# A change to a kernel

A Trainium2 kernel in raw Bass. Each change is traced through the code before it is run; then its result is given, and at the end why.

## The inputs

From the reference program:

~~~python
kernel_name = 'mk_hybrid_d1_jaxref_r4_7b71c8'
~~~

The reference program's inputs, by name, type and shape:

~~~text
L0_attn_a_x: float32 [8, 512, 256]
L0_attn_a_qkv_w: float32 [768, 256]
L0_attn_a_qkv_b: float32 [768]
L0_attn_a_out_w: float32 [256, 256]
L0_attn_a_out_b: float32 [256]
L0_attn_b_Wq: float32 [256, 256]
L0_attn_b_Wk: float32 [256, 256]
L0_attn_b_Wv: float32 [256, 256]
L0_attn_b_Wo: float32 [256, 256]
L0_ffn_Wq: float32 [256, 256]
L0_ffn_routers: float32 [255, 256]
L0_ffn_leaf_keys: float32 [256, 256]
L0_ffn_leaf_values: float32 [256, 256]
L0_ffn_Wout_w: float32 [256, 256]
L0_ffn_Wout_b: float32 [256]
~~~

## The kernel

This version passes the check below. Parts that the changes do not touch are left out, as marked.

~~~python
from contextlib import ExitStack
import numpy as np
import concourse.bass as bass
from concourse import mybir
F32 = mybir.dt.float32
BF16 = mybir.dt.bfloat16
ALU = mybir.AluOpType
ACT = mybir.ActivationFunctionType
AX_X = mybir.AxisListType.X
P = 128
BATCH, T, D = 8, 512, 256
HEADS = 16
DH = D // HEADS
PAIRS = DH // 2
TILES = T // P
KC = D // P
LEVELS = 8
LEAVES = 2 ** LEVELS
NODES = LEAVES - 1
EPS = 1e-5
THETA = 10000.0
SCALE = float(DH) ** -0.5
MASKED = -1e30
DMA = 16
GROUP = 4
GROUPS = HEADS // GROUP
COLS = 32
BLOCKS = P // COLS
VALUE = DH + 1
# ... lines 30 to 32 left out
SPLIT_ROWS = SPLITS * DH
SHIFT_ROW = SPLIT_ROWS
STACK_ROWS = SPLIT_ROWS + 1
STEPS = GROUPS * TILES
SLOTS = STEPS * GROUP
GROUP_SLOTS = SLOTS // GROUPS
LEAD = 28
CATCH_UP = 8
SHIFT_LAG = 2
MIX_LAG = 8
OUT_LAG = MIX_LAG + 1
TURN_LAG = MIX_LAG + 5
RING = 4
SCORE_BANKS = 3
# ... lines 47 to 53 stand in the diff
    ("turn_block", 0, (30,), 31), ("turn_block", 1, (31,), 32),
    ("gates", 0, (35, 37), 38), ("gates", 1, (38, 39), 40),
    ("leaves", 0, (), 42), ("leaves", 1, (), 43), ("leaves", 2, (), 44), ("leaves", 3, (), 45), ("leaves", 4, (), 46),
    ("turn_leaves", 0, (49,), 50), ("turn_leaves", 1, (53,), 54),
# ... lines 58 to 64 stand in the diff
    ("heads_k", 0, (1, 2), 3), ("heads_k", 1, (3, 5), 6), ("heads_q", 0, (6, 7), 8), ("heads_q", 1, (10, 11), 12),
# ... lines 66 to 75 stand in the diff
    ("rotate_k", 0, (), 10), ("rotate_k", 1, (), 11), ("high_k", 0, (), 11), ("high_k", 1, (), 12),
    ("products_q", 0, (), 12), ("products_q", 1, (), 12), ("products_q", 2, (), 14), ("products_q", 3, (), 14),
    ("rest_k", 0, (), 12), ("rest_k", 1, (), 13), ("middle_k", 0, (), 13), ("middle_k", 1, (), 14),
    ("low_k", 0, (), 16), ("low_k", 1, (), 16), ("rotate_q", 0, (), 18), ("rotate_q", 1, (), 19),
    ("high_q", 0, (), 19), ("high_q", 1, (), 20), ("rest_q", 0, (), 20), ("rest_q", 1, (), 21),
    ("middle_q", 0, (), 21), ("middle_q", 1, (), 22), ("low_q", 0, (), 22), ("low_q", 1, (), 23),
)
PREPARE_FIRST = (
    ("moments", 0, 0), ("spread", 0, 0), ("normalize", 0, 0), ("normalize", 1, 0), ("moments", 1, 0), ("spread", 1, 0),
    ("normalize", 2, 0), ("normalize", 3, 0), ("load_second", 0, 0), ("turn_normed", 0, 0), ("turn_normed", 1, 0),
    ("heads_k", 0, 0), ("high_k", 0, 0), ("heads_q", 0, 0), ("high_q", 0, 0), ("rest_k", 0, 0), ("rest_q", 0, 0),
    ("middle_k", 0, 0), ("middle_q", 0, 0), ("low_k", 0, 0), ("low_q", 0, 0),
    ("centre", 0, 0), ("moments", 0, 1), ("moments", 1, 1), ("spread", 0, 1),
    ("heads_k", 1, 0), ("high_k", 1, 0), ("heads_q", 1, 0), ("high_q", 1, 0), ("rest_k", 1, 0), ("rest_q", 1, 0),
    ("middle_k", 1, 0), ("middle_q", 1, 0), ("low_k", 1, 0),
    ("normalize", 0, 1), ("normalize", 1, 1), ("normalize", 2, 1), ("normalize", 3, 1), ("low_q", 1, 0),
    ("fold", 0, 0), ("values", 0, 0), ("values", 1, 0),
)
PREPARE_SECOND = (
    ("turn_normed", 0, (-26,), -25), ("turn_normed", 1, (-25,), -24), ("heads_k", 0, (-23, -21), -20),
    ("heads_k", 1, (-19, -17), -16), ("heads_q", 0, (-15, -13), -12), ("heads_q", 1, (-10, -9), -9),
    ("values", 0, (-9, -9), -9),
)
SECOND_STEPS = {(step, i) for step, i, m in PREPARE_FIRST if m == 1} | {work[:2] for work in PREPARE_SECOND}
FINISH_LAST = (
    ("turn_attended", 0), ("turn_attended", 1), ("project_out", 0), ("project_out", 1), ("moments", 0), ("spread", 0),
    ("turn_block", 0), ("moments", 1), ("spread", 1), ("turn_block", 1), ("gates", 0), ("gates", 1),
    ("leaves", 0), ("leaves", 1), ("leaves", 2), ("leaves", 3), ("leaves", 4),
    ("leaves", 5), ("leaves", 6), ("leaves", 7), ("leaves", 8), ("leaves", 9),
# ... lines 105 to 111 stand in the diff
    "scores_full", "max_done", "shift_row", "shift_sent0", "shift_sent1", "keyed_full",
    "exp_done", "causal_done", "mixed_done", "out_ready", "out_turned", "inverse_done", "attended",
    "moments_done", "spread_done", "variance", "rstd", "scaled", "normed", "turned_full", "turned", "added_full",
    "x_ready", "biased", "gates_full", "gates", "level_done", "heads_full", "raw_ready", "product_done",
    "rotated", "high", "rest", "middle", "low", "values_full", "values_ready", "stacked0", "stacked1",
    "x_loaded", "x_again", "spilled", "stored",
)
def causal(n):
    return n >= PHASES - AHEAD or (n >= AHEAD and n % 2 == AHEAD % 2)
def element(n):
    if n >= PHASES - AHEAD:
        return n - PHASES + BATCH
    return n if n < AHEAD else (n - AHEAD) // 2 + (0 if causal(n) else AHEAD)
def alone(n):
    return n < 0 or n >= PHASES
def tiles(i, n):
    return range(2 * i, 2 * i + 2) if alone(n) else range(TILES)
def head_of(n, g, j):
    return (HEADS // 2) * (g % 2) + 2 * j + g // 2 if n == 0 else GROUP * g + j
def first_call(step, i, m):
    return step, i, m, -1 if m == 0 else 0
def prepare_work(m):
    for step, i, slots, slot in PREPARE_CAUSAL if causal(m) else PREPARE_PLAIN:
# ... lines 135 to 140 stand in the diff
        for slots, slot, step, i in prepare_work(m):
            if 0 <= slot + SLOTS * (m - 1 - n) < SLOTS:
                yield tuple(at % SLOTS for at in slots), slot % SLOTS, step, i, m
def schedule(n):
    due = {}
    for _, slot, step, i, m in sorted(work_of(n), key=lambda w: w[1]):
        due.setdefault(slot, []).append((step, i, m))
    return due
def matmul_schedule(n):
    due = {}
    for slots, _, step, i, m in sorted(work_of(n), key=lambda w: w[1]):
        for part, slot in enumerate(slots):
            due.setdefault(slot, []).append((step, i, m, part))
# ... lines 154 to 158 left out
def score_unit(n, slot):
    n, unit = n + (slot + LEAD) // SLOTS, (slot + LEAD) % SLOTS
# ... lines 161 to 163 left out
def units_since(n, unit):
    before = [(p, u) for p in (n - 1, n) for u in range(SLOTS) if (p, u) < (n, unit)]
    return next(i for i, (p, u) in enumerate(reversed(before)) if score_bank(p, u) == score_bank(n, unit))
def shift_due(n, unit):
    return unit % 16 == SHIFT_LAG and 16 < n * SLOTS + unit < PHASES * SLOTS + 16
# ... lines 169 to 172 left out
def work_banks():
    uses = [first_call(step, i, m) for step, i, m in PREPARE_FIRST if step in BANK_STEPS]
    uses += [(step, i, 1, 0) for step, i, _, _ in sorted(PREPARE_SECOND, key=lambda w: w[2][0])]
    for n in range(PHASES + 1):
        for slot in range(-LEAD if n == 0 else 0, SLOTS if n < PHASES else 0):
            if slot >= 0:
                if out_due(n, slot) is not None:
                    uses.append(("turn_out", n, slot))
                uses += [(step, i, m, n) for step, i, m, part in matmul_schedule(n).get(slot, ()) if part == 0]
    uses.append(("turn_out", PHASES, 0))
    uses += [(step, i, PHASES - 1, PHASES) for step, i in FINISH_LAST if step in BANK_STEPS]
    return {use: at % 2 for at, use in enumerate(uses)}
class Count:
    def __init__(self):
        self.n = dict.fromkeys(EVENTS, 0)
        self.last_read = {}
    def add(self, event, times=1):
        self.n[event] += times
    def some(self, event, back=0):
        return self.n[event] > back
    def of(self, event, back=0):
        return self.n[event] - back
    def next(self, event):
        self.add(event)
        return self.of(event)
def build(nc, x, w, out):
    with ExitStack() as ctx:
        def sb(name, shape, dt=F32):
            return ctx.enter_context(nc.sbuf_tensor(name, shape, dt))
        def bank(name, shape):
            return ctx.enter_context(nc.psum_tensor(name, shape, F32))
        def sem(name):
            return ctx.enter_context(nc.semaphore(name))
        weights = {k: sb(k, [P, KC, D]) for k in ("a_q", "a_k", "a_v", "a_o", "b_q", "b_k", "b_v", "b_o")}
# ... lines 207 to 213 stand in the diff
        mask_b = sb("mask_b", [P, T], BF16)
        minus_half = sb("minus_half", [P, TILES])
        x_in = sb("x_in", [P, TILES, D])
        x_again = sb("x_again", [P, TILES, D])
        x_plain = sb("x_plain", [P, TILES, D])
        spill = nc.dram_tensor("spill", (BATCH, T, D), F32, kind="Internal").ap()
        x_causal = sb("x_causal", [P, TILES, D])
        q_stack = [sb(f"q_stack{s}", [P, HEADS, T], BF16) for s in range(2)]
        k_stack = [sb(f"k_stack{s}", [P, HEADS, T], BF16) for s in range(2)]
# ... lines 223 to 228 stand in the diff
        parts = {k: [sb(f"{k}_part{i}", [P, 2, T], BF16) for i in range(3)] for k in "qk"}
        scratch = sb("scratch", [P, 5, 1024])
        probs = [sb(f"probs{i}", [P, GROUP, T]) for i in range(RING)]
        out_raw = [sb(f"out_raw{i}", [P, T]) for i in range(2)]
        neg_max = [sb(f"neg_max{i}", [P, COLS], BF16) for i in range(2)]
        shift_rows = [sb(f"shift_rows{i}", [P, COLS], BF16) for i in range(2)]
        inverse = sb("inverse", [P, TILES, GROUP])
        moments = sb("moments", [P, TILES, 6])
        spread = {k: sb(f"spread_{k}", [P, TILES, 2]) for k in ("heads", "block")}
        variance = {k: sb(f"variance_{k}", [P, TILES]) for k in ("heads", "block")}
        rstd = {k: sb(f"rstd_{k}", [P, TILES]) for k in ("heads", "block")}
        offset = sb("offset", [P, TILES])
        router_mean = sb("router_mean", [P, KC])
# ... lines 242 to 245 left out
        def staged(i, n):
            room = (x_plain, x_causal)[i // 2][:, 2 * (i % 2):2 * (i % 2) + 2, :].rearrange("p t n -> p (t n)")
            return room[:, 0:KC * n].rearrange("p (k n) -> p k n", k=KC)
# ... lines 249 to 252 left out
        def rest_of(which, m):
            return halves_of(1) if which == "q" and not causal(m) else halves_of(4)
# ... lines 255 to 259 left out
        def by_tile(bank):
            return bank[:, :].rearrange("p (t n) -> p t n", t=2)
        def by_head(bank):
            return bank[:, :].rearrange("p (q j c) -> p q j c", q=TILES, j=GROUP)
        on = {name: sem(name) for name in EVENTS}
        first_loaded = sem("first_loaded")
        fold_loaded = sem("fold_loaded")
        rest_loaded = sem("rest_loaded")
        zeroed = sem("zeroed")
        constants = sem("constants")
        ones_made = sem("ones_made")
# ... lines 271 to 283 stand in the diff
            if name in weights:
                dst, src = weights[name][:, :, :], by_rows(w[name])
            elif name in head_bias:
# ... lines 287 to 292 stand in the diff
                dst, src = (cosine if name == "cosine" else sine)[:, :], w[name]
            else:
                at = FOLD.index(name)
                dst, src = staged(at, w[name].shape[1]), by_rows(w[name])
            eng.dma_start(dst, src).then_inc(loaded, DMA)
        def program(core, steps, opening, lead, closing):
            def phase(n):
                due = schedule(n)
                for slot in range(SLOTS):
                    core(n, slot)
                    for step, i, m in due.get(slot, ()):
# ... lines 304 to 309 left out
            for slot in range(-LEAD, -CATCH_UP):
                lead(0, slot)
                for step, i, _, at in PREPARE_SECOND:
                    if at == slot and step in steps:
# ... lines 314 to 320 left out
        def norm_of(m, n):
            return "heads" if n < m else "block"
        def stream(m, n):
            if n < m:
                return x_in
            return x_causal if causal(m) else x_plain
        def source(m):
            return spill if causal(m) else x
        @block.sync
        def _(sp):
# ... lines 331 to 333 left out
            def load_x(m):
# ... lines 335 to 337 left out
                if causal(m):
                    sp.wait_ge(on["spilled"], count.of("spilled") * DMA)
                    sp.nop(nofuse=True)
                sp.dma_start(x_in[:, :, :], one(source(m), element(m))).then_inc(on["x_loaded"], DMA)
            def load_again(m):
# ... lines 343 to 345 left out
                sp.dma_start(x_again[:, :, :], one(source(m), element(m))).then_inc(on["x_again"], DMA)
            def send_shift(n, slot):
# ... lines 348 to 351 left out
                sp.wait_ge(on["shift_row"], count.next("shift_row"))
# ... lines 353 to 356 left out
                for b in range(BLOCKS):
                    sp.dma_start(row[:, :, b, :], shift_rows[g % 2][COLS * b:COLS * b + GROUP * TILES, :])\
                      .then_inc(sent, DMA)
            def stack_half(which, part, c):
                held = on["stacked0"] if c == 0 else half_stacked
                heads = slice(HEADS // 2 * c, HEADS // 2 * (c + 1))
                for r, holds in enumerate(QUERY_PARTS if which == "q" else KEY_PARTS):
                    if holds == part:
                        sp.dma_start((q_stack if which == "q" else k_stack)[0][r:SPLIT_ROWS:SPLITS, heads, :],
                                     parts[which][part][:, c, :]).then_inc(held, DMA)
            def stack(m, which, part):
                dst = (q_stack if which == "q" else k_stack)[m % 2]
                held = on["stacked0"] if m % 2 == 0 else on["stacked1"]
                for r, holds in enumerate(QUERY_PARTS if which == "q" else KEY_PARTS):
                    if holds == part and causal(m):
                        for c in range(2):
                            rows = slice(r + SPLITS * PAIRS * c, r + SPLITS * PAIRS * (c + 1), SPLITS)
                            sp.dma_start(dst[rows, :, :], parts[which][part][:, c, :]).then_inc(held, DMA)
                    elif holds == part:
                        sp.dma_start(dst[r:SPLIT_ROWS:SPLITS, :, :], parts[which][part][:, :, :]).then_inc(held, DMA)
# ... lines 377 to 427 left out
            def project_out(m, i, n, bank):
                count.add("x_ready")
            def mix(m, i, n, bank):
                count.add("x_ready")
                if i == 1 and not causal(m):
                    sp.wait_ge(on["x_ready"], count.of("x_ready"))
                    sp.nop(nofuse=True)
                    sp.dma_start(one(spill, element(m)), x_plain[:, :, :]).then_inc(on["spilled"], DMA)
                    count.add("spilled")
                if causal(m) and (i == 1 or alone(n)):
# ... lines 438 to 440 left out
                    sp.dma_start(one(out, element(m))[:, some[0]:some[-1] + 1, :],
                                 x_causal[:, some[0]:some[-1] + 1, :]).then_inc(on["stored"], DMA)
# ... lines 443 to 451 left out
            sp.sem_inc(on["stored"], DMA)
            count.add("stored")
            sp.sem_inc(on["spilled"], DMA)
            count.add("spilled")
            load_x(0)
            for name in FIRST:
                load_weight(sp, name, first_loaded)
            for name in FOLD:
                load_weight(sp, name, fold_loaded)
            program(core, dict(high_k=stack_high("k"), middle_k=stack_middle("k"),
                                          low_k=stack_low("k"), high_q=stack_high("q"),
                                          middle_q=stack_middle("q"), low_q=stack_low("q"),
                                          normalize=normalize, project_out=project_out, mix=mix,
                                          load_second=load_second), opening, send_shift, closing)
            sp.wait_ge(on["stored"], count.of("stored") * DMA)
        @block.gpsimd
        def _(pool):
# ... lines 469 to 474 left out
            for s in range(2):
                pool.memset(v_flat[s][:, TILES * HEADS * VALUE:], 0.0).then_inc(zeroed, 1)
                pool.memset(values_of(s)[:, :, :, DH:VALUE], 1.0).then_inc(constants, 1)
# ... lines 478 to 482 left out
            ones = parts["k"][2][0:HEADS, 0, :]
            pool.memset(ones, 1.0).then_inc(ones_made, 1)
            pool.wait_ge(ones_made, 1)
            for s in range(2):
                pool.dma_start(k_stack[s][SHIFT_ROW:STACK_ROWS, :, :], ones).then_inc(ones_set, DMA)
            def core(n, slot):
                step, r = slot // 4, slot % 4
                if r == 3:
                    count.add("exp_done", GROUP)
                    if causal(n):
                        kb = step % TILES
                        tile = probs[step % RING][:, :, P * kb:P * kb + P]
                        pool.wait_ge(on["exp_done"], count.of("exp_done"))
                        pool.nop(nofuse=True)
                        pool.affine_select(out=tile, in_=tile, compare_op=ALU.is_ge, fill=0.0, base=0,
# ... lines 498 to 503 stand in the diff
            def bias_input(m, i, n, bank):
                if i == 0:
                    count.add("x_again")
                if not causal(m):
                    if i == 0:
                        pool.wait_ge(on["x_again"], count.of("x_again") * DMA)
                        pool.nop(nofuse=True)
                    add_bias(x_again, i, "a_o_bias")
            def spread_step(m, i, n, bank):
                pool.wait_ge(on["variance"], count.next("variance"))
                pool.nop(nofuse=True)
# ... lines 515 to 519 left out
                if 0 <= n < m:
                    pool.wait_ge(on["rstd"], count.of("rstd"))
                    pool.nop(nofuse=True)
                    pool.tensor_tensor(offset[:, some], spread[which][:, some, 0], rstd[which][:, some], ALU.mult)\
# ... lines 524 to 526 left out
            def products(which):
                def step(m, i, n, bank):
                    if not causal(m):
                        return
                    c = i // 2
                    if i % 2 == 0:
                        pool.wait_ge(on["raw_ready"], count.next("raw_ready"))
                        pool.nop(nofuse=True)
                    if i == 0 and count.some("rotated"):
                        pool.wait_ge(on["rotated"], count.of("rotated"))
                        pool.nop(nofuse=True)
                    dst, factor = (by_sin, sine) if i % 2 else (by_cos, cosine)
                    pool.tensor_tensor(dst[:, c, :], raw[which][:, c, :], factor[:, :], ALU.mult)\
                        .then_inc(on["product_done"], 1)
                return step
            def heads(m, i, n, bank):
                if not causal(m):
                    count.add("raw_ready")
# ... lines 545 to 547 left out
            def low_part(which):
                def step(m, i, n, bank):
                    if m == 0 and which == "k" and i == 0:
                        pool.wait_ge(ones_set, 2 * DMA)
                    pool.wait_ge(on["middle"], count.next("middle"))
# ... lines 553 to 556 left out
            def opening():
                pool.wait_ge(rest_loaded, DMA * len(REST))
            def closing():
                pass
            program(core, dict(bias_input=bias_input, spread=spread_step, normalize=normalize,
                                            heads_k=heads, heads_q=heads,
                                            products_k=products("k"), products_q=products("q"),
                                            rotate_k=rotate, rotate_q=rotate, low_k=low_part("k"),
                                            low_q=low_part("q")), opening, lambda n, slot: None, closing)
        @block.scalar
        def _(act):
            count = Count()
            act.wait_ge(first_loaded, DMA * len(FIRST))
            def core(n, slot):
# ... lines 571 to 577 left out
                act.wait_ge(on["keyed_full"], count.next("keyed_full"))
# ... lines 579 to 583 left out
            def copy_out(g, begun):
                act.wait_ge(on["mixed_done"], count.of("mixed_done", begun))
                act.activation(out_raw[g % 2][:, :], ps_out[:, :], ACT.Copy).then_inc(on["out_ready"], 1)
# ... lines 587 to 590 left out
            def turn(m, i, n, bank):
                act.wait_ge(on["turned_full"], count.next("turned_full"))
                dst = turned_heads if n < m else turned_block
                act.activation(dst[:, :, 2 * P * i:2 * P * i + 2 * P],
                               bank[:, :].rearrange("p (k n) -> p k n", k=KC), ACT.Copy).then_inc(on["turned"], 1)
            def gates(m, i, n, bank):
                act.wait_ge(on["gates_full"], count.next("gates_full"))
                act.wait_ge(on["rstd"], count.of("rstd"))
                for t in (2 * i, 2 * i + 1):
                    last = act.activation(tanh_gates[:, t, 0:NODES], by_tile(bank)[:, t % 2, 0:NODES], ACT.Tanh,
                                          scale=rstd["block"][:, t:t + 1])
                last.then_inc(on["gates"], 1)
# ... lines 603 to 606 left out
            def normalize(m, t, n, bank):
# ... lines 608 to 612 left out
                act.activation(normed_heads[:, t, :], stream(m, n)[:, t, :], ACT.Identity, scale=rstd["heads"][:, t:t + 1],
                               bias=offset[:, t:t + 1]).then_inc(on["normed"], 1)
            def low_step(m, i, n, bank):
                count.add("low")
            def heads(which):
                def step(m, i, n, bank):
                    act.wait_ge(on["heads_full"], count.next("heads_full"))
                    dst = raw[which][:, i, :]
                    if causal(m):
                        act.activation(dst, bank[:, :], ACT.Copy).then_inc(on["raw_ready"], 1)
                    else:
                        act.activation(dst, bank[:, :], ACT.Identity,
                                       bias=head_bias[f"a_{which}_bias"][:, i:i + 1]).then_inc(on["raw_ready"], 1)
                    count.add("raw_ready")
                return step
            def high_part(which):
                def step(m, i, n, bank):
                    if causal(m):
                        act.wait_ge(on["rotated"], count.next("rotated"))
                    else:
                        act.wait_ge(on["raw_ready"], count.of("raw_ready"))
                    if m == 1 and which == "k" and i == 0:
                        act.wait_ge(on["stacked0"], PLAIN_DMAS * DMA)
                        act.wait_ge(half_stacked, PLAIN_DMAS * DMA)
                    act.activation(parts[which][0][:, i, :], raw[which][:, i, :], ACT.Copy).then_inc(on["high"], 1)
                return step
            def middle_part(which):
                def step(m, i, n, bank):
                    act.wait_ge(on["rest"], count.next("rest"))
                    act.activation(parts[which][1][:, i, :], rest_of(which, m)[:, i, :], ACT.Copy)\
# ... lines 643 to 654 stand in the diff
                                           high_q=high_part("q"), middle_k=middle_part("k"),
                                           middle_q=middle_part("q"), values=values), opening,
                    lambda n, slot: None, closing)
        @block.vector
        def _(dve):
            count = Count()
            def largest(n, slot):
                n, unit, g, j, qt = score_unit(n, slot)
                if n < PHASES:
                    keys = P * (qt + 1) if causal(n) else T
                    dve.wait_ge(on["scores_full"], count.next("scores_full"))
                    src, dst = ps_max[score_bank(n, unit)][:, 0:keys], neg_max[g % 2][:, TILES * j + qt:TILES * j + qt + 1]
                    if causal(n):
                        dve.tensor_tensor_reduce(out=src, in0=src, in1=mask_b[:, T - keys:], scale=-1.0,
                                                 scalar=-MASKED, op0=ALU.add, op1=ALU.min, accum_out=dst)\
                           .then_inc(on["max_done"], 1)
                    else:
                        dve.tensor_reduce(out=dst, in_=src, axis=AX_X, op=ALU.max, negate=True)\
                           .then_inc(on["max_done"], 1)
                    count.add("max_done")
                if shift_due(n, unit):
# ... lines 676 to 678 left out
                    if count.some(f"shift_sent{h}"):
                        dve.wait_ge(sent, count.of(f"shift_sent{h}") * DMA)
                    count.add(f"shift_sent{h}", BLOCKS)
                    dve.transpose(shift_rows[h][:, :], neg_max[h][:, :]).then_inc(on["shift_row"], 1)
            def divide(n, g, bank):
# ... lines 684 to 687 left out
                dve.wait_ge(on["out_turned"], count.next("out_turned"))
                dve.reciprocal(inverse[:, :, :], turned[:, :, :, DH]).then_inc(on["inverse_done"], 1)
                dve.wait_ge(on["inverse_done"], count.next("inverse_done"))
                apart = head_of(n, g, 1) - head_of(n, g, 0)
                first = DH * head_of(n, g, 0) // (DH * apart)
                dst = attended[:, :, :].rearrange("p q (j e d) -> p q j e d", e=apart, d=DH)
                dst = dst[:, :, first:first + GROUP, head_of(n, g, 0) % apart, :]
                dve.tensor_tensor(dst, turned[:, :, :, 0:DH],
# ... lines 696 to 704 left out
            def centre(m, i, n, bank):
                dve.wait_ge(fold_loaded, DMA * len(FOLD))
# ... lines 707 to 709 left out
                dve.tensor_scalar(router_mean[:, :], router_mean[:, :], 1.0 / D, None, ALU.mult).then_inc(summed, 1)
# ... lines 711 to 714 left out
            def fold(m, i, n, bank):
# ... lines 716 to 720 left out
                dve.wait_ge(leaf_sum, KC)
# ... lines 722 to 724 left out
            def add(m, i, bank, src):
                two = slice(2 * i, 2 * i + 2)
                dst = x_causal if causal(m) else x_plain
                dve.wait_ge(on["added_full"], count.next("added_full"))
                dve.tensor_tensor(dst[:, two, :], by_tile(bank), src[:, two, :], ALU.add).then_inc(on["x_ready"], 1)
                count.add("x_ready")
            def project_out(m, i, n, bank):
                if i == 0:
                    count.add("x_again")
                if i == 0 and causal(m):
                    dve.wait_ge(on["x_again"], count.of("x_again") * DMA)
                    dve.wait_ge(on["stored"], count.next("stored") * DMA)
                elif not causal(m):
                    dve.wait_ge(on["biased"], count.next("biased"))
                    if i == 0:
                        dve.wait_ge(on["spilled"], count.next("spilled") * DMA)
                add(m, i, bank, x_again)
            def mix(m, i, n, bank):
                add(m, i, bank, stream(m, n))
            def moments_step(m, i, n, bank):
                src = stream(m, n)
                if src is x_in and i == 0:
                    dve.wait_ge(on["x_loaded"], count.next("x_loaded") * DMA)
                elif n >= m:
                    dve.wait_ge(on["x_ready"], count.of("x_ready"))
                for t in (2 * i, 2 * i + 1):
                    last = dve.bn_stats(moments[:, t, :], src[:, t, :])
                last.then_inc(on["moments_done"], 1)
                count.add("moments_done")
            def spread_step(m, i, n, bank):
# ... lines 755 to 758 left out
                for t in some:
                    last = dve.bn_aggr(spread[which][:, t, :], moments[:, t, :])
                last.then_inc(on["spread_done"], 1)
                dve.wait_ge(on["spread_done"], count.next("spread_done"))
# ... lines 763 to 768 left out
            def normalize(m, t, n, bank):
# ... lines 770 to 772 left out
                dve.tensor_scalar(normed_heads[:, t, :], stream(m, n)[:, t, :], spread["heads"][:, t, 0:1],
                                  rstd["heads"][:, t:t + 1], ALU.subtract, ALU.mult).then_inc(on["normed"], 1)
            def leaves(m, i, n, bank):
                some, i = tiles(i // len(LEAF_LEVELS), n), i % len(LEAF_LEVELS)
                if i == 0:
                    count.add("gates", len(some) // 2)
                    dve.wait_ge(on["gates"], count.of("gates"))
                    dve.wait_ge(on["low"], count.of("low"))
                some = slice(some[0], some[-1] + 1)
                for level in LEAF_LEVELS[i]:
# ... lines 783 to 787 left out
                    if level == 0:
                        dve.tensor_scalar(below[:, :, :, 0], gate, -1.0, 1.0, ALU.mult, ALU.add)
                        last = dve.tensor_scalar(below[:, :, :, 1], gate, 1.0, None, ALU.add)
                    else:
                        dve.wait_ge(on["level_done"], count.of("level_done"))
                        if left:
                            last = dve.scalar_tensor_tensor(out=below[:, :, :, 0], in0=gate, scalar=1.0, in1=above,
                                                            op0=ALU.subtract, op1=ALU.mult, reverse0=True)
                        if right:
                            last = dve.scalar_tensor_tensor(out=below[:, :, :, 1], in0=gate, scalar=1.0, in1=above,
                                                            op0=ALU.add, op1=ALU.mult)
                    last.then_inc(on["level_done"], 1)
                    count.add("level_done")
            def rotate(which):
                def step(m, i, n, bank):
                    if not causal(m):
# ... lines 804 to 810 left out
                        dve.tensor_tensor(raw[which][:, 1, :], by_sin[:, 0, :], by_cos[:, 1, :], ALU.add)\
                           .then_inc(on["rotated"], 1)
                return step
            def rest_part(which):
                def step(m, i, n, bank):
                    dve.wait_ge(on["high"], count.next("high"))
                    if which == "q" and causal(m):
                        dve.wait_ge(on["low"], count.of("low"))
                    dve.tensor_tensor(rest_of(which, m)[:, i, :], raw[which][:, i, :], parts[which][0][:, i, :],
                                      ALU.subtract).then_inc(on["rest"], 1)
                    count.add("rest")
# ... lines 822 to 847 stand in the diff
                count.add(event)
                count.last_read[bank.name] = event, count.n[event]
            pe.wait_ge(constants, 6)
            pe.wait_ge(first_loaded, DMA * len(FIRST))
            def scores(n, unit, g, j, qt):
                if n == 0 and unit == SLOTS // 2:
                    pe.wait_ge(half_stacked, PLAIN_DMAS * DMA)
                if unit == 0:
                    held = on["stacked0"] if n % 2 == 0 else on["stacked1"]
                    count.add(f"stacked{n % 2}", CAUSAL_DMAS if causal(n) else PLAIN_DMAS)
                    pe.wait_ge(held, count.of(f"stacked{n % 2}") * DMA)
                h = GROUP * g + j
                keys = P * (qt + 1) if causal(n) else T
# ... lines 861 to 864 left out
                dst = ps_max[score_bank(n, unit)]
                pe.matmul(dst[:, 0:keys], q_stack[n % 2][0:SPLIT_ROWS, h, P * qt:P * qt + P],
# ... lines 867 to 871 left out
            def by_key(n, slot):
                step, j = slot // GROUP, slot % GROUP
                g, kb = step // TILES, step % TILES
                q0 = P * kb if causal(n) else 0
                if kb == 0 and j == 0:
                    sent = on["shift_sent0"] if g % 2 == 0 else on["shift_sent1"]
                    count.add(f"shift_sent{g % 2}", BLOCKS)
                    pe.wait_ge(sent, count.of(f"shift_sent{g % 2}") * DMA)
# ... lines 880 to 885 left out
            def mixed(n, step, begun):
                g, kb = step // TILES, step % TILES
                q0 = P * kb if causal(n) else 0
                if causal(n):
                    pe.wait_ge(on["causal_done"], count.next("causal_done"))
                else:
                    pe.wait_ge(on["exp_done"], count.of("exp_done", begun))
                if step == 0:
                    pe.wait_ge(on["values_ready"], count.of("values_ready"))
# ... lines 895 to 898 left out
                for j in range(GROUP):
                    at = VALUE * (HEADS * kb + head_of(n, g, j))
                    last = pe.matmul(ps_out[COLS * j:COLS * j + COLS, q0:T], v_flat[n % 2][:, at:at + COLS],
                                     probs[step % RING][:, j, q0:T], start=(kb == 0), stop=(kb == TILES - 1),
                                     tile_position=(0, COLS * j))
                last.then_inc(on["mixed_done"], 1)
            def turn_out(g, begun, bank):
                pe.wait_ge(on["out_ready"], count.of("out_ready", begun))
                take(bank, "attended")
                for qt in range(TILES):
                    last = pe.transpose(bank[:, P * qt:P * qt + P], out_raw[g % 2][:, P * qt:P * qt + P], ident[:, :])
                last.then_inc(on["out_turned"], 1)
# ... lines 911 to 922 left out
            def fold(m, i, n, bank, parts):
                pe.wait_ge(fold_loaded, DMA * len(FOLD))
                pe.wait_ge(centred, KC)
# ... lines 926 to 929 left out
                for c in range(KC):
                    for k in range(KC):
                        last = pe.matmul(ps_key[c][:, 0:D], staged(2, D)[:, k, P * c:P * c + P], staged(3, D)[:, k, :],
                                         start=(k == 0), stop=(k == KC - 1))
                last.then_inc(fold_full, 1)
            def opening():
                pe.wait_ge(folded, KC + 1)
                pe.wait_ge(ones_set, 2 * DMA)
# ... lines 938 to 942 left out
            def turn_tiles(src, i, bank):
                take(bank, "turned")
                for k in range(KC):
                    for t in range(2):
                        last = pe.transpose(by_tile(bank)[:, k, P * t:P * t + P], src[:, 2 * i + t, P * k:P * k + P],
                                            ident[:, :])
                last.then_inc(on["turned_full"], 1)
            def turn_attended(m, i, n, bank, parts):
                pe.wait_ge(on["attended"], count.of("attended"))
                turn_tiles(attended, i, bank)
            def turn_normed(m, i, n, bank, parts):
# ... lines 954 to 956 left out
            def turn_block(m, i, n, bank, parts):
                pe.wait_ge(on["x_ready"], added[i])
                turn_tiles(stream(m, n), i, bank)
            def turn_leaves(m, i, n, bank, parts):
# ... lines 961 to 964 left out
            def rows(turned, weight, i, bank, width, read, parts, full):
                if 0 in parts:
                    pe.wait_ge(on["turned"], count.of("turned"))
                    take(bank, read)
                for t in parts:
                    tile = slice(P * (2 * i + t), P * (2 * i + t + 1))
                    for k in range(KC):
                        last = pe.matmul(by_tile(bank)[:, t, 0:width], turned[:, k, tile], weight[:, k, 0:width],
                                         start=(k == 0), stop=(k == KC - 1))
                if 1 in parts:
                    last.then_inc(on[full], 1)
            added = {}
            def project_out(m, i, n, bank, parts):
                rows(turned_block, weights["b_o" if causal(m) else "a_o"], i, bank, D, "x_ready", parts, "added_full")
                added[i] = count.of("x_ready")
            def gates(m, i, n, bank, parts):
                rows(turned_block, gate_w, i, bank, NODES, "gates", parts, "gates_full")
            def mix(m, i, n, bank, parts):
# ... lines 983 to 988 stand in the diff
                    if 0 in parts:
                        pe.wait_ge(on["turned"], count.of("turned"))
                        take(bank, "raw_ready")
                    for k in parts:
                        last = pe.matmul(bank[:, :], weight[:, k, P * i:P * i + P], turned_heads[:, k, :],
                                         start=(k == 0), stop=(k == KC - 1))
                    if 1 in parts:
                        last.then_inc(on["heads_full"], 1)
                return step
# ... lines 998 to 1004 stand in the diff
                    steps[step](m, i, first_call(step, i, m)[3], bank_of.get(first_call(step, i, m)), whole)
            opening()
            for slot in range(-LEAD, -CATCH_UP):
                ahead(0, slot)
                for step, i, at, _ in PREPARE_SECOND:
                    for part in (p for p, a in enumerate(at) if a == slot):
                        steps[step](1, i, 0, bank_of[step, i, 1, 0], (part,))
            for n in range(PHASES):
                due = matmul_schedule(n)
                for slot in range(SLOTS):
# ... lines 1015 to 1021 left out
def by_pairs(weight):
    inner = weight.shape[1:]
    return np.moveaxis(weight.reshape((HEADS, PAIRS, 2) + inner), (0, 1, 2), (2, 1, 0)).reshape((D,) + inner)
def by_dims(weight):
    inner = weight.shape[1:]
    return np.moveaxis(weight.reshape((HEADS // 2, 2, DH) + inner), (0, 1, 2), (2, 0, 1)).reshape((D,) + inner)
def rope_tables():
    rates = np.float32(THETA) ** (-(np.float32(2.0) * np.arange(PAIRS, dtype=np.float32)) / np.float32(DH))
    angles = np.repeat(rates.astype(np.float32), HEADS)[:, None] * np.arange(T, dtype=np.float32)[None, :]
    return np.cos(angles).astype(np.float32), np.sin(angles).astype(np.float32)
def kernel(**inputs):
# ... lines 1033 to 1037 left out
    arrays = dict(
        x=a["attn_a_x"],
        a_q=by_dims(qkv[:D]).T, a_k=by_dims(qkv[D:2 * D]).T, a_v=qkv[2 * D:].T, a_o=a["attn_a_out_w"].T,
        a_q_bias=by_dims(qkv_b[:D]).reshape(2, P).T, a_k_bias=by_dims(qkv_b[D:2 * D]).reshape(2, P).T,
        a_v_bias=qkv_b[2 * D:], a_o_bias=a["attn_a_out_b"],
        b_q=by_pairs(a["attn_b_Wq"]).T, b_k=by_pairs(a["attn_b_Wk"]).T, b_v=a["attn_b_Wv"].T, b_o=a["attn_b_Wo"].T,
        ffn_q=a["ffn_Wq"], routers=a["ffn_routers"].T, leaf_values=a["ffn_leaf_values"].T, ffn_o=a["ffn_Wout_w"].T,
        ffn_bias=a["ffn_Wout_b"], cosine=cos, sine=sin,
# ... lines 1046 to 1052 left out
~~~

## The check

Each version is built for the chip and then run in the instruction-level simulator with its race detector on. The run must end, and the outputs must be finite and agree with the reference within bounds. A version can fail by a data race, a semaphore race, a deadlock, NaN or inf, wrong values, a read of memory that it has not written, or a refusal by the build. The simulator fills memory that was never written with NaN and refuses most reads of bytes that still belong to an earlier tile.

## Change 1, to the kernel above

~~~diff
--- before.py
+++ after.py
@@ -47,7 +47,7 @@
 PHASES = 2 * BATCH
 AHEAD = 4
 FINISH = (
-    ("bias_input", 0, (), 1), ("bias_input", 1, (), 3),
+    ("bias_input", 0, (), 0), ("bias_input", 1, (), 1),
     ("turn_attended", 0, (13,), 14), ("turn_attended", 1, (14,), 15),
     ("project_out", 0, (18, 19), 20), ("moments", 0, (), 21),
     ("project_out", 1, (21, 22), 23), ("moments", 1, (), 23), ("spread", 0, (), 24),
@@ -58,7 +58,7 @@
     ("mix", 0, (58, 59), 60), ("mix", 1, (61, 62), 63),
 )
 PREPARE = (
-    ("moments", 0, (), 37 - SLOTS), ("moments", 1, (), 38 - SLOTS), ("spread", 0, (), 39 - SLOTS),
+    ("moments", 0, (), 37 - SLOTS), ("moments", 1, (), 38 - SLOTS), ("spread", 0, (), 40 - SLOTS),
     ("normalize", 0, (), 43 - SLOTS), ("normalize", 1, (), 45 - SLOTS),
     ("normalize", 2, (), 47 - SLOTS), ("normalize", 3, (), 49 - SLOTS),
     ("turn_normed", 0, (50 - SLOTS,), 51 - SLOTS), ("turn_normed", 1, (54 - SLOTS,), 55 - SLOTS),
@@ -66,10 +66,10 @@
     ("values", 0, (26, 27), 28), ("values", 1, (43, 45), 46),
 )
 PREPARE_PLAIN = PREPARE + (
-    ("high_k", 0, (), 3), ("rest_k", 0, (), 4), ("middle_k", 0, (), 5), ("low_k", 0, (), 6),
-    ("high_k", 1, (), 6), ("rest_k", 1, (), 7), ("middle_k", 1, (), 8), ("low_k", 1, (), 9),
-    ("high_q", 0, (), 8), ("rest_q", 0, (), 10), ("middle_q", 0, (), 11), ("low_q", 0, (), 12),
-    ("high_q", 1, (), 12), ("rest_q", 1, (), 13), ("middle_q", 1, (), 14), ("low_q", 1, (), 15),
+    ("high_k", 0, (), 3), ("rest_k", 0, (), 4), ("middle_k", 0, (), 5), ("low_k", 0, (), 8),
+    ("high_k", 1, (), 6), ("rest_k", 1, (), 7), ("middle_k", 1, (), 8), ("low_k", 1, (), 12),
+    ("high_q", 0, (), 8), ("rest_q", 0, (), 10), ("middle_q", 0, (), 11), ("low_q", 0, (), 13),
+    ("high_q", 1, (), 12), ("rest_q", 1, (), 13), ("middle_q", 1, (), 14), ("low_q", 1, (), 16),
 )
 PREPARE_CAUSAL = PREPARE + (
     ("products_k", 0, (), 4), ("products_k", 1, (), 4), ("products_k", 2, (), 7), ("products_k", 3, (), 7),
@@ -105,7 +105,7 @@
     ("turn_leaves", 0), ("mix", 0), ("turn_leaves", 1), ("mix", 1),
 )
 LEAF_LEVELS = ((0, 1, 2, 3), (4, 5), (6,), (7,), (7,))
-BANK_STEPS = ("turn_attended", "project_out", "turn_normed", "turn_block", "gates", "turn_leaves", "mix", "heads_k", "heads_q",
+BANK_STEPS = ("turn_attended", "bias_fold", "project_out", "turn_normed", "turn_block", "gates", "turn_leaves", "mix", "heads_k", "heads_q",
               "values")
 PLAIN_DMAS, CAUSAL_DMAS = 2 * SPLITS, 4 * SPLITS
 EVENTS = (
@@ -135,6 +135,8 @@
         if m > 1 or (step, i) not in SECOND_STEPS:
             yield slots, slot, step, i
 def work_of(n):
+    if n == 0:
+        yield (17,), 18, "bias_fold", 0, 0
     if n > 0:
         yield from ((slots, slot, step, i, n - 1) for step, i, slots, slot in FINISH)
     for m in range(max(n + 1, 1), min(n + 3, PHASES)):
@@ -207,7 +209,8 @@
         gate_w = sb("gate_w", [P, KC, D])
         leaf_w = sb("leaf_w", [P, KC, D])
         head_bias = {k: sb(k, [P, 2]) for k in ("a_q_bias", "a_k_bias")}
-        wide_bias = {k: sb(k, [P, D]) for k in ("a_v_bias", "a_o_bias")}
+        wide_bias = {k: sb(k, [P, D]) for k in ("a_o_bias",)}
+        value_bias = sb("value_bias", [P, KC])
         cosine = sb("cosine", [P, T])
         sine = sb("sine", [P, T])
         ident = sb("ident", [P, P])
@@ -223,6 +226,7 @@
         v_flat = [sb(f"v_ones{s}", [P, TILES * HEADS * VALUE + COLS - VALUE]) for s in range(2)]
         def values_of(s):
             return v_flat[s][:, 0:TILES * HEADS * VALUE].rearrange("p (t h d) -> p t h d", t=TILES, h=HEADS)
+        bias_cols = sb("bias_cols", [P, KC, P])
         turned_heads = sb("turned_heads", [P, KC, T])
         turned_block = sb("turned_block", [P, KC, T])
         attended = sb("attended", [P, TILES, D])
@@ -271,13 +275,16 @@
         ones_set = sem("ones_set")
         fold_full = sem("fold_full")
         half_stacked = sem("half_stacked")
+        bias_spread = sem("bias_spread")
+        bias_full = sem("bias_full")
+        bias_folded = sem("bias_folded")
         summed = sem("summed")
         centred = sem("centred")
         leaf_sum = sem("leaf_sum")
         folded = sem("folded")
-        FIRST = ("a_k", "a_q", "a_v", "a_k_bias", "a_q_bias", "a_v_bias")
+        FIRST = ("a_k", "a_q", "a_v", "a_k_bias", "a_q_bias")
         FOLD = ("ffn_q", "routers", "leaf_values", "ffn_o", "ffn_bias")
-        REST = ("a_o", "b_q", "b_k", "b_v", "b_o", "a_o_bias", "cosine", "sine")
+        REST = ("a_v_bias", "a_o", "b_q", "b_k", "b_v", "b_o", "a_o_bias", "cosine", "sine")
         block = ctx.enter_context(nc.Block())
         def load_weight(eng, name, loaded):
             by_rows = lambda ap: ap.rearrange("(k p) n -> p k n", p=P)
@@ -287,6 +294,10 @@
                 dst, src = head_bias[name][:, :], w[name]
             elif name in wide_bias:
                 dst, src = wide_bias[name][:, :], w[name].partition_broadcast(P)
+            elif name == "a_v_bias":
+                eng.dma_start(value_bias[:, :], w[name].rearrange("(k p) -> p k", p=P),
+                              allow_slow_non_contiguous=True).then_inc(loaded, DMA)
+                return
             elif name == "ffn_bias":
                 dst, src = attended[:, 0, :], w[name].partition_broadcast(P)
             elif name in ("cosine", "sine"):
@@ -498,6 +509,9 @@
                                            pattern=[[0, GROUP], [1, P]], channel_multiplier=-1)\
                             .then_inc(on["causal_done"], 1)
             def add_bias(dst, i, bias):
+                if i == 0:
+                    pool.wait_ge(bias_folded, 1)
+                    pool.nop(nofuse=True)
                 two = dst[:, 2 * i:2 * i + 2, :]
                 row = wide_bias[bias][:, :].unsqueeze(1).broadcast_to([P, 2, D])
                 pool.tensor_tensor(two, two, row, ALU.add).then_inc(on["biased"], 1)
@@ -643,12 +657,10 @@
                        .then_inc(on["middle"], 1)
                 return step
             def values(m, i, n, bank):
-                count.add("values_full")
-                if causal(m):
-                    act.wait_ge(on["values_full"], count.of("values_full"))
-                    act.activation(values_of(m % 2)[:, 2 * i:2 * i + 2, :, 0:DH],
-                                   by_tile(bank).rearrange("p t (h d) -> p t h d", h=HEADS), ACT.Copy)\
-                       .then_inc(on["values_ready"], 1)
+                act.wait_ge(on["values_full"], count.next("values_full"))
+                act.activation(values_of(m % 2)[:, 2 * i:2 * i + 2, :, 0:DH],
+                               by_tile(bank).rearrange("p t (h d) -> p t h d", h=HEADS), ACT.Copy)\
+                   .then_inc(on["values_ready"], 1)
             program(core, dict(turn_attended=turn, turn_normed=turn, turn_block=turn, turn_leaves=turn, gates=gates,
                                            spread=spread_step, normalize=normalize, low_k=low_step, low_q=low_step,
                                            heads_k=heads("k"), heads_q=heads("q"), high_k=high_part("k"),
@@ -822,26 +834,27 @@
                 return step
             def low_step(m, i, n, bank):
                 count.add("low")
-            def values(m, i, n, bank):
-                dst = values_of(m % 2)[:, 2 * i:2 * i + 2, :, 0:DH]
-                src = by_tile(bank).rearrange("p t (h d) -> p t h d", h=HEADS)
-                if m == 0 and i == 0:
-                    dve.wait_ge(first_loaded, DMA * len(FIRST))
-                count.add("values_full")
-                if not causal(m):
-                    dve.wait_ge(on["values_full"], count.of("values_full"))
-                    bias = wide_bias["a_v_bias"][:, :].rearrange("p (h d) -> p h d", h=HEADS).unsqueeze(1)
-                    dve.tensor_tensor(dst, src, bias.broadcast_to([P, 2, HEADS, DH]), ALU.add)\
-                       .then_inc(on["values_ready"], 1)
+            def bias_fold(m, i, n, bank):
+                dve.wait_ge(rest_loaded, DMA * len(REST))
+                for k in range(KC):
+                    last = dve.tensor_copy(bias_cols[:, k, :], value_bias[:, k:k + 1].broadcast_to([P, P]))
+                last.then_inc(bias_spread, 1)
+                dve.wait_ge(bias_full, 1)
+                dve.tensor_tensor(wide_bias["a_o_bias"][:, :], wide_bias["a_o_bias"][:, :], bank[:, 0:D], ALU.add)\
+                   .then_inc(bias_folded, 1)
             program(core, dict(project_out=project_out, mix=mix, moments=moments_step, spread=spread_step,
                                            normalize=normalize, leaves=leaves, rotate_k=rotate("k"),
                                            rotate_q=rotate("q"), rest_k=rest_part("k"), rest_q=rest_part("q"),
-                                           low_k=low_step, low_q=low_step, values=values,
+                                           low_k=low_step, low_q=low_step, bias_fold=bias_fold,
                                            centre=centre, fold=fold), opening, largest, closing)
         @block.tensor
         def _(pe):
             count = Count()
+            folding = []
             def take(bank, event):
+                if bank.name in folding:
+                    folding.remove(bank.name)
+                    pe.wait_ge(bias_folded, 1)
                 if bank.name in count.last_read:
                     read, n = count.last_read[bank.name]
                     pe.wait_ge(on[read], count.of(read, count.n[read] - n))
@@ -983,6 +996,15 @@
                 rows(turned_block, leaf_w, i, bank, D, "x_ready", parts, "added_full")
             def values(m, i, n, bank, parts):
                 rows(turned_heads, weights["b_v" if causal(m) else "a_v"], i, bank, D, "values_ready", parts, "values_full")
+            def bias_fold(m, i, n, bank, parts):
+                pe.wait_ge(bias_spread, 1)
+                read, at = count.last_read[bank.name]
+                pe.wait_ge(on[read], count.of(read, count.n[read] - at))
+                for k in range(KC):
+                    last = pe.matmul(bank[:, 0:D], bias_cols[:, k, :], weights["a_o"][:, k, :],
+                                     start=(k == 0), stop=(k == KC - 1))
+                last.then_inc(bias_full, 1)
+                folding.append(bank.name)
             def heads(which):
                 def step(m, i, n, bank, parts):
                     weight = weights[("b_" if causal(m) else "a_") + which]
@@ -998,7 +1020,7 @@
             steps = dict(turn_attended=turn_attended, turn_normed=turn_normed, turn_block=turn_block,
                          turn_leaves=turn_leaves,
                          project_out=project_out, gates=gates, mix=mix, values=values,
-                         heads_k=heads("k"), heads_q=heads("q"), fold=fold)
+                         heads_k=heads("k"), heads_q=heads("q"), fold=fold, bias_fold=bias_fold)
             whole = range(2)
             for step, i, m in PREPARE_FIRST:
                 if step in steps:
~~~

### Trace

1. The hunks, in order.
   - FINISH: `bias_input` moves from slots 1 and 3 to 0 and 1.
   - PREPARE: `spread` moves from 39 to 40.
   - PREPARE_PLAIN: the `low_*` steps move to 8, 12, 13 and 16.
   - BANK_STEPS gains `bias_fold`.
   - `work_of(0)` gains `(17,), 18, "bias_fold", 0, 0`.
   - `wide_bias` keeps only `a_o_bias`. `value_bias` [128, 2] and `bias_cols` [128, 2, 128] are new.
   - Semaphores `bias_spread`, `bias_full` and `bias_folded` are new.
   - `a_v_bias` goes from FIRST to REST, with its own strided load.
   - Pool: `add_bias` waits on `bias_folded`.
   - Scalar: `values` serves every phase, and the vector `values` is removed.
   - Vector: `bias_fold` is added.
   - Tensor: `bias_fold` and the `folding` list in `take` are added.

2. Arithmetic. Softmax rows sum to 1, so the value bias passes through attention unchanged and contributes `a_v_bias @ a_o`. The load puts `bias[128k+p]` in `value_bias[p,k]`, and `bias_cols[p,k,:]` repeats it over 128 columns. The matmul `bank[:,0:D] = sum_k bias_cols[:,k,:].T @ a_o[:,k,:]` gives that row on all 128 partitions. `a_v` and `a_o` keep natural order and `a_v_bias` is not permuted. Only `not causal(m)` calls `add_bias`, and only those phases have the bias. The values are right.

3. Operands. The matmul has K=128, M=128, N=256 fp32: 1 KiB, inside one bank. The vector add reads one tensor from PSUM and one from SBUF, which is allowed. SBUF changes by -1 KiB (a_v_bias), +8 bytes and +1 KiB, so space closes.

4. Writers before readers. `bias_cols` is written after `dve.wait_ge(rest_loaded, DMA * len(REST))`, and REST contains both `a_v_bias` and `a_o`. The tensor engine reads `a_o` after `bias_spread`, which follows that wait. `load_weight` increments `loaded` on the new path too, and `len(REST)` is computed, so the counts 9 and 5 agree. First reads are covered.

5. The bank of `bias_fold`. `work_banks` lists `(step, i, m, n)` from `matmul_schedule(0)`, so (bias_fold, 0, 0, 0) gets a bank. The matmul waits for the bank's last reader through `count.last_read`. The next `take` of that bank finds its name in `folding` and waits for `bias_folded >= 1`, after the vector read. Does the shifted parity hurt? All users take banks from the same table, so a changed alternation remains guarded by `take`. No collision.

6. Pool. `pool.wait_ge(bias_folded, 1)` runs at the first `bias_input`, phase 1 slot 0. The vector step belongs to phase 0 slot 18. The order is sound if that step ends. The wait for `x_again` remains. Where sync issues `load_again` is left out, so slot 0 is only judged as guarded data, which it is.

7. Moved lows. Plain middles are at 5, 8, 11, 14; lows at 8, 12, 13, 16. The k0, k1, q0, q1 order stays, so the n-th `on["middle"]` still belongs to the n-th low. The q rest uses `halves_of(1)` and the k rest `halves_of(4)`, so rest_q at 10 and 13 does not overwrite what low_k1 reads at 12. The vector tree waits for `low` at slot 42. This closes.

8. `spread` at 40. On scalar, `gates` 1 is also at 40. `sorted` is stable and FINISH is yielded first, so `gates` waits for an `rstd` count without the new spread. `rstd["block"]` was produced earlier in the phase, so the smaller count suffices.

9. Scalar `values`. It waits `on["values_full"]` by count and increments `values_ready`, which `take(bank, "values_ready")` counts for every m. Overwriting `v_flat[m % 2]` is ordered by `values_full`, because the tensor engine's matmuls complete in program order (the Trainium skill, TensorE). The removed vector wait on `first_loaded` protected the old bias only.

10. Now the new two-way exchange. Tensor at phase 0, slot 17: `pe.wait_ge(bias_spread, 1)`. Its increment is in the vector step scheduled at slot 18. In every other printed entry, the tensor slot precedes the consumer slot, and inputs come from earlier slots: turn_normed at 50 after normalize at 49, turn_leaves 0 at 49 after leaves at 46. Here the tensor engine needs something from a later vector slot. Can the vector engine reach slot 18 while tensor stands at 17?

11. In `program`, each slot runs `core(n, slot)` and then the due steps. The vector core must place the maxima for phase slots. `largest(0, 18)` maps through `score_unit` to unit 18 + 28 = 46 and waits `dve.wait_ge(on["scores_full"], count.next("scores_full"))`. On tensor the scores of unit 46 belong to slot 18. Leads are aligned: both engines start at slot -LEAD, tensor with `ahead(0, slot)`, vector with `largest(0, slot)`. The vector core body and the tensor slot body are left out. With the alignment the printed leads show, tensor at 17 has issued scores up to unit 45 only.

12. By hand at slot 17: tensor issues unit 45, then stops at `bias_spread >= 1`, value 0. Vector finishes unit 45, enters slot 18 and waits for the 47th `scores_full`, value 46. The copies that increment `bias_spread` stand behind that wait. The Trainium skill (PSUM) states that the vector queue is strict FIFO, so they cannot pass it; the tensor engine only pulls weight loads ahead, never matmuls. Neither engine moves.

13. Could the three score banks release it? They allow tensor to run ahead of vector in time, but tensor's own program has the blocking wait before slot 18's scores. Could catch-up slots help? CATCH_UP is 8, from slots -8 to -1, and range(-LEAD, -CATCH_UP) shows these are deferred, never extra units. Only a tensor body that issues the score of the next slot would release it; the printed names do not show one.

14. Ranking. The cycle tensor slot 17 -> vector slot 18 -> score unit 46 -> tensor slot 18 is met in phase 0 on every schedule, if the left-out slot bodies keep the printed alignment. No other step gives a race, bad value or build refusal. The forecast is a hang in the first phase; the residual doubt is the left-out slot bodies.

Verdict before the run: it deadlocks (chance of passing: 37 in 100).

### Result

The version deadlocked.

~~~text
DeadlockException: Deadlock detected!
simulate(): machine quiescent with 15 timeline(s) still parked — deadlock:
  Core 0: PE waits for DVE, DVE waits for PE.
  Core 0: PE is stuck at I-9606 (EventSemaphore, just before kernel.py:1004): bias_spread (Sem152) is 0 and must be >= 1. DVE I-5702 (TensorCopy, kernel.py:840) would add 1, but comes 2 instructions after I-5699, where DVE is stuck.
  Core 0: DVE
~~~

## Trying a fix

Step 12 found it: PE I-9606 is its stop at `bias_spread`, 0 against 1; DVE I-5702 is the last `bias_cols` copy, and I-5699 likely its unit-46 wait, the message being cut there. The copies need a vector slot before 17; the addition can stay at 18.

~~~diff
--- before.py
+++ after.py
@@ -137,4 +137,5 @@
 def work_of(n):
     if n == 0:
+        yield (), 14, "bias_columns", 0, 0
         yield (17,), 18, "bias_fold", 0, 0
     if n > 0:
@@ -835,9 +836,10 @@
             def low_step(m, i, n, bank):
                 count.add("low")
-            def bias_fold(m, i, n, bank):
+            def bias_columns(m, i, n, bank):
                 dve.wait_ge(rest_loaded, DMA * len(REST))
                 for k in range(KC):
                     last = dve.tensor_copy(bias_cols[:, k, :], value_bias[:, k:k + 1].broadcast_to([P, P]))
                 last.then_inc(bias_spread, 1)
+            def bias_fold(m, i, n, bank):
                 dve.wait_ge(bias_full, 1)
                 dve.tensor_tensor(wide_bias["a_o_bias"][:, :], wide_bias["a_o_bias"][:, :], bank[:, 0:D], ALU.add)\
@@ -846,5 +848,6 @@
                                            normalize=normalize, leaves=leaves, rotate_k=rotate("k"),
                                            rotate_q=rotate("q"), rest_k=rest_part("k"), rest_q=rest_part("q"),
-                                           low_k=low_step, low_q=low_step, bias_fold=bias_fold,
+                                           low_k=low_step, low_q=low_step, bias_columns=bias_columns,
+                                           bias_fold=bias_fold,
                                            centre=centre, fold=fold), opening, largest, closing)
         @block.tensor
~~~

At slot 14 the copies need scores only through unit 42, issued before tensor slot 17. The addition still follows `bias_full`. The empty slot tuple adds no matmul or bank use, and no tile or semaphore is added. The vector engine waits for `rest_loaded` four slots earlier, likely already met. The remaining risk is a second fault, for instance in the moved `bias_input` or low steps, hidden behind the stop in phase 0. Chance of passing: 83 in 100.

The patched version passed the check.

The pass confirms that the earlier copies cure the deadlock and that the check finds no second fault behind it; the patched version was not run on a chip. Nothing of the change is given up. "before 17" is too narrow: by step 12, unit 45 is issued before the stop, so slot 17 would likely do too. Unit 46 stays a guess at left-out lines. No run tried slot 17.

## Why change 1 failed

The rule comes from the code: a producer must stand in its engine's program ahead of anything that needs the consumer's later work.

Before the change no printed tensor step waited on an entry of a later vector slot. The value bias was added by the vector `values`, after its matmul, with no answer back to that matmul.

A chip would hang too (not run): the Trainium skill's PSUM page makes VectorE strict FIFO and says matmuls start in program order.

The trace in hindsight. Steps 11 and 12 decided it, with the slot alignment and the copies standing behind a vector wait.

Step 10 is false in "In every other printed entry, the tensor slot precedes the consumer slot". In PREPARE_SECOND, `("heads_q", 1, (-10, -9), -9)` and `("values", 0, (-9, -9), -9)` have the last tensor slot equal to the consumer slot.

Steps 11 to 13 rest on left-out slot bodies. Step 13's "these are deferred, never extra units" is a guess. The deadlock settles that no tensor work ahead of the wait releases the vector engine, and the patched version shows that copies at vector slot 14 are reached in time.

To carry over. When a two-engine step gains a first half on the consumer's engine, give that half its own entry, at a place that its engine reaches without any work that the matmul's engine issues after its wait. Check what each engine must pass before it reaches its increment, including the per-slot core work.
